# Moving group preparation from the end of a chunk to the start of the next, and splitting the top MLP into two interleaved steps

A Trainium2 kernel in raw Bass, reviewed for correctness before it was run.

## The reference

~~~python
import numpy as np
import jax
import jax.numpy as jnp
def _softmax(x, axis=-1):
    return jax.nn.softmax(x, axis=axis)
def _gelu(x):
    return jax.nn.gelu(x, approximate=True)
def _silu(x):
    return jax.nn.silu(x)
def _sigmoid(x):
    return jax.nn.sigmoid(x)
def _layernorm(x, axis=-1, eps=1e-05):
    m = jnp.mean(x, axis=axis, keepdims=True)
    v = jnp.var(x, axis=axis, keepdims=True)
    return (x - m) / jnp.sqrt(v + eps)
def _scatter_add(tgt, idx, src, axis=0):
    return tgt.at[idx].add(src)
def _segment_sum(src, seg, n):
    return jax.ops.segment_sum(src, seg, n)
kernel_name = 'mk_dlrm_tower_d1_rec_r8_9814b5'
def setup_inputs(seed: int=0):
    np.random.seed(seed)
    _w = jnp.asarray
    def _rec_inputs():
        import jax
        import jax.numpy as jnp
        _tk = jax.random.key(seed)
        dense_ctx = jax.random.normal(jax.random.fold_in(_tk, 190), (2048, 16), jnp.float32)
        ids = jnp.stack([jax.random.randint(jax.random.fold_in(_tk, 200 + f), (2048,), 0, v, jnp.int32) for f, v in enumerate([12500, 1250, 1000, 12500, 125000, 125000, 1000, 125000, 1250, 1000, 12500, 1250, 125000, 12500, 1250, 1000, 12500, 12500, 125000, 12500, 125000, 1000, 1000, 1000, 12500, 12500, 12500, 1250, 1000, 1000, 1000, 12500, 1000, 1250, 12500, 1000, 1000, 1250, 1000, 12500])], axis=1)
        tbl_0 = 0.05 * jax.random.normal(jax.random.fold_in(_tk, 500 + 0), (12500, 32), jnp.float32)
        tbl_1 = 0.05 * jax.random.normal(jax.random.fold_in(_tk, 500 + 1), (1250, 32), jnp.float32)
        tbl_2 = 0.05 * jax.random.normal(jax.random.fold_in(_tk, 500 + 2), (1000, 32), jnp.float32)
        tbl_3 = 0.05 * jax.random.normal(jax.random.fold_in(_tk, 500 + 3), (12500, 32), jnp.float32)
        tbl_4 = 0.05 * jax.random.normal(jax.random.fold_in(_tk, 500 + 4), (125000, 32), jnp.float32)
        tbl_5 = 0.05 * jax.random.normal(jax.random.fold_in(_tk, 500 + 5), (125000, 32), jnp.float32)
        tbl_6 = 0.05 * jax.random.normal(jax.random.fold_in(_tk, 500 + 6), (1000, 32), jnp.float32)
        tbl_7 = 0.05 * jax.random.normal(jax.random.fold_in(_tk, 500 + 7), (125000, 32), jnp.float32)
        tbl_8 = 0.05 * jax.random.normal(jax.random.fold_in(_tk, 500 + 8), (1250, 32), jnp.float32)
        tbl_9 = 0.05 * jax.random.normal(jax.random.fold_in(_tk, 500 + 9), (1000, 32), jnp.float32)
        tbl_10 = 0.05 * jax.random.normal(jax.random.fold_in(_tk, 500 + 10), (12500, 32), jnp.float32)
        tbl_11 = 0.05 * jax.random.normal(jax.random.fold_in(_tk, 500 + 11), (1250, 32), jnp.float32)
        tbl_12 = 0.05 * jax.random.normal(jax.random.fold_in(_tk, 500 + 12), (125000, 32), jnp.float32)
        tbl_13 = 0.05 * jax.random.normal(jax.random.fold_in(_tk, 500 + 13), (12500, 32), jnp.float32)
        tbl_14 = 0.05 * jax.random.normal(jax.random.fold_in(_tk, 500 + 14), (1250, 32), jnp.float32)
        tbl_15 = 0.05 * jax.random.normal(jax.random.fold_in(_tk, 500 + 15), (1000, 32), jnp.float32)
        tbl_16 = 0.05 * jax.random.normal(jax.random.fold_in(_tk, 500 + 16), (12500, 32), jnp.float32)
        tbl_17 = 0.05 * jax.random.normal(jax.random.fold_in(_tk, 500 + 17), (12500, 32), jnp.float32)
        tbl_18 = 0.05 * jax.random.normal(jax.random.fold_in(_tk, 500 + 18), (125000, 32), jnp.float32)
        tbl_19 = 0.05 * jax.random.normal(jax.random.fold_in(_tk, 500 + 19), (12500, 32), jnp.float32)
        tbl_20 = 0.05 * jax.random.normal(jax.random.fold_in(_tk, 500 + 20), (125000, 32), jnp.float32)
        tbl_21 = 0.05 * jax.random.normal(jax.random.fold_in(_tk, 500 + 21), (1000, 32), jnp.float32)
        tbl_22 = 0.05 * jax.random.normal(jax.random.fold_in(_tk, 500 + 22), (1000, 32), jnp.float32)
        tbl_23 = 0.05 * jax.random.normal(jax.random.fold_in(_tk, 500 + 23), (1000, 32), jnp.float32)
        tbl_24 = 0.05 * jax.random.normal(jax.random.fold_in(_tk, 500 + 24), (12500, 32), jnp.float32)
        tbl_25 = 0.05 * jax.random.normal(jax.random.fold_in(_tk, 500 + 25), (12500, 32), jnp.float32)
        tbl_26 = 0.05 * jax.random.normal(jax.random.fold_in(_tk, 500 + 26), (12500, 32), jnp.float32)
        tbl_27 = 0.05 * jax.random.normal(jax.random.fold_in(_tk, 500 + 27), (1250, 32), jnp.float32)
        tbl_28 = 0.05 * jax.random.normal(jax.random.fold_in(_tk, 500 + 28), (1000, 32), jnp.float32)
        tbl_29 = 0.05 * jax.random.normal(jax.random.fold_in(_tk, 500 + 29), (1000, 32), jnp.float32)
        tbl_30 = 0.05 * jax.random.normal(jax.random.fold_in(_tk, 500 + 30), (1000, 32), jnp.float32)
        tbl_31 = 0.05 * jax.random.normal(jax.random.fold_in(_tk, 500 + 31), (12500, 32), jnp.float32)
        tbl_32 = 0.05 * jax.random.normal(jax.random.fold_in(_tk, 500 + 32), (1000, 32), jnp.float32)
        tbl_33 = 0.05 * jax.random.normal(jax.random.fold_in(_tk, 500 + 33), (1250, 32), jnp.float32)
        tbl_34 = 0.05 * jax.random.normal(jax.random.fold_in(_tk, 500 + 34), (12500, 32), jnp.float32)
        tbl_35 = 0.05 * jax.random.normal(jax.random.fold_in(_tk, 500 + 35), (1000, 32), jnp.float32)
        tbl_36 = 0.05 * jax.random.normal(jax.random.fold_in(_tk, 500 + 36), (1000, 32), jnp.float32)
        tbl_37 = 0.05 * jax.random.normal(jax.random.fold_in(_tk, 500 + 37), (1250, 32), jnp.float32)
        tbl_38 = 0.05 * jax.random.normal(jax.random.fold_in(_tk, 500 + 38), (1000, 32), jnp.float32)
        tbl_39 = 0.05 * jax.random.normal(jax.random.fold_in(_tk, 500 + 39), (12500, 32), jnp.float32)
        _rk = jax.random.fold_in(_tk, 7)
        W_top1 = 0.0354441 * jax.random.normal(jax.random.fold_in(_tk, 801), (796, 512), jnp.float32)
        W_top2 = 0.0441942 * jax.random.normal(jax.random.fold_in(_tk, 802), (512, 256), jnp.float32)
        W_top3 = 0.0625 * jax.random.normal(jax.random.fold_in(_tk, 803), (256, 1), jnp.float32)
        b_top1 = jnp.zeros((512,), jnp.float32)
        b_top2 = jnp.zeros((256,), jnp.float32)
        return (dense_ctx, ids, tbl_0, tbl_1, tbl_2, tbl_3, tbl_4, tbl_5, tbl_6, tbl_7, tbl_8, tbl_9, tbl_10, tbl_11, tbl_12, tbl_13, tbl_14, tbl_15, tbl_16, tbl_17, tbl_18, tbl_19, tbl_20, tbl_21, tbl_22, tbl_23, tbl_24, tbl_25, tbl_26, tbl_27, tbl_28, tbl_29, tbl_30, tbl_31, tbl_32, tbl_33, tbl_34, tbl_35, tbl_36, tbl_37, tbl_38, tbl_39, W_top1, b_top1, W_top2, b_top2, W_top3)
    dense_ctx, ids, tbl_0, tbl_1, tbl_2, tbl_3, tbl_4, tbl_5, tbl_6, tbl_7, tbl_8, tbl_9, tbl_10, tbl_11, tbl_12, tbl_13, tbl_14, tbl_15, tbl_16, tbl_17, tbl_18, tbl_19, tbl_20, tbl_21, tbl_22, tbl_23, tbl_24, tbl_25, tbl_26, tbl_27, tbl_28, tbl_29, tbl_30, tbl_31, tbl_32, tbl_33, tbl_34, tbl_35, tbl_36, tbl_37, tbl_38, tbl_39, W_top1, b_top1, W_top2, b_top2, W_top3 = _rec_inputs()
    def _L0_rec_setup():
        import jax, jax.numpy as jnp
        import numpy as np
        NUM_FIELDS = 40
        _I_IDX, _J_IDX = np.triu_indices(NUM_FIELDS, k=1)
        key = jax.random.key(seed)
        k1, k2 = jax.random.split(key)
        batch, num_fields, embed_dim = (1024, NUM_FIELDS, 32)
        num_interactions = num_fields * (num_fields - 1) // 2
        embeddings = jax.random.normal(k1, (batch, num_fields, embed_dim), dtype=jnp.float32)
        W = jax.random.normal(k2, (num_interactions, embed_dim, embed_dim), dtype=jnp.float32)
        return {'embeddings': embeddings, 'W': W}
    _L0_rec_all = _L0_rec_setup()
    _L0_rec_in = {k: v for k, v in _L0_rec_all.items() if k in ('W',)}
    del _L0_rec_all
    return {'dense_ctx': dense_ctx, 'ids': ids, 'tbl_0': tbl_0, 'tbl_1': tbl_1, 'tbl_2': tbl_2, 'tbl_3': tbl_3, 'tbl_4': tbl_4, 'tbl_5': tbl_5, 'tbl_6': tbl_6, 'tbl_7': tbl_7, 'tbl_8': tbl_8, 'tbl_9': tbl_9, 'tbl_10': tbl_10, 'tbl_11': tbl_11, 'tbl_12': tbl_12, 'tbl_13': tbl_13, 'tbl_14': tbl_14, 'tbl_15': tbl_15, 'tbl_16': tbl_16, 'tbl_17': tbl_17, 'tbl_18': tbl_18, 'tbl_19': tbl_19, 'tbl_20': tbl_20, 'tbl_21': tbl_21, 'tbl_22': tbl_22, 'tbl_23': tbl_23, 'tbl_24': tbl_24, 'tbl_25': tbl_25, 'tbl_26': tbl_26, 'tbl_27': tbl_27, 'tbl_28': tbl_28, 'tbl_29': tbl_29, 'tbl_30': tbl_30, 'tbl_31': tbl_31, 'tbl_32': tbl_32, 'tbl_33': tbl_33, 'tbl_34': tbl_34, 'tbl_35': tbl_35, 'tbl_36': tbl_36, 'tbl_37': tbl_37, 'tbl_38': tbl_38, 'tbl_39': tbl_39, 'W_top1': W_top1, 'b_top1': b_top1, 'W_top2': W_top2, 'b_top2': b_top2, 'W_top3': W_top3, 'L0_rec_W': _L0_rec_in['W']}
def reference(dense_ctx, ids, tbl_0, tbl_1, tbl_2, tbl_3, tbl_4, tbl_5, tbl_6, tbl_7, tbl_8, tbl_9, tbl_10, tbl_11, tbl_12, tbl_13, tbl_14, tbl_15, tbl_16, tbl_17, tbl_18, tbl_19, tbl_20, tbl_21, tbl_22, tbl_23, tbl_24, tbl_25, tbl_26, tbl_27, tbl_28, tbl_29, tbl_30, tbl_31, tbl_32, tbl_33, tbl_34, tbl_35, tbl_36, tbl_37, tbl_38, tbl_39, W_top1, b_top1, W_top2, b_top2, W_top3, L0_rec_W):
    import jax
    import jax.numpy as jnp
    def _L0_rec_ref(embeddings, W):
        import jax, jax.numpy as jnp
        import numpy as np
        NUM_FIELDS = 40
        _I_IDX, _J_IDX = np.triu_indices(NUM_FIELDS, k=1)
        vi = embeddings[:, _I_IDX, :]
        vj = embeddings[:, _J_IDX, :]
        return jnp.einsum('bke,kef,bkf->bk', vi, W, vj)
    e = jnp.stack([tbl_0[ids[:, 0]], tbl_1[ids[:, 1]], tbl_2[ids[:, 2]], tbl_3[ids[:, 3]], tbl_4[ids[:, 4]], tbl_5[ids[:, 5]], tbl_6[ids[:, 6]], tbl_7[ids[:, 7]], tbl_8[ids[:, 8]], tbl_9[ids[:, 9]], tbl_10[ids[:, 10]], tbl_11[ids[:, 11]], tbl_12[ids[:, 12]], tbl_13[ids[:, 13]], tbl_14[ids[:, 14]], tbl_15[ids[:, 15]], tbl_16[ids[:, 16]], tbl_17[ids[:, 17]], tbl_18[ids[:, 18]], tbl_19[ids[:, 19]], tbl_20[ids[:, 20]], tbl_21[ids[:, 21]], tbl_22[ids[:, 22]], tbl_23[ids[:, 23]], tbl_24[ids[:, 24]], tbl_25[ids[:, 25]], tbl_26[ids[:, 26]], tbl_27[ids[:, 27]], tbl_28[ids[:, 28]], tbl_29[ids[:, 29]], tbl_30[ids[:, 30]], tbl_31[ids[:, 31]], tbl_32[ids[:, 32]], tbl_33[ids[:, 33]], tbl_34[ids[:, 34]], tbl_35[ids[:, 35]], tbl_36[ids[:, 36]], tbl_37[ids[:, 37]], tbl_38[ids[:, 38]], tbl_39[ids[:, 39]]], axis=1)
    z = _L0_rec_ref(e, L0_rec_W)
    z = z.reshape(z.shape[0], -1)
    h = jnp.concatenate([z, dense_ctx], axis=1)
    h = jnp.maximum(h @ W_top1 + b_top1, 0.0)
    h = jnp.maximum(h @ W_top2 + b_top2, 0.0)
    y = h @ W_top3
    return y
_drawn_inputs = setup_inputs
def setup_inputs(seed=0):
    import zlib
    import numpy as np
    out = dict(_drawn_inputs(seed))
    spreads = {'b_top1': (0.0, 0.1), 'b_top2': (0.0, 0.1)}
    factors = {}
    for name, (base, spread) in spreads.items():
        noise = np.random.default_rng([zlib.crc32(name.encode()), seed]).standard_normal(out[name].shape)
        drawn = base * np.exp(spread * noise) if base else spread * noise
        out[name] = jnp.asarray(drawn.astype(out[name].dtype))
    for name, factor in factors.items():
        out[name] = (out[name] * factor).astype(out[name].dtype)
    return out
~~~

## The kernel before

This version passed the check below.

~~~python
from contextlib import ExitStack
import concourse.bass as bass
from concourse import mybir
from concourse.alu_op_type import AluOpType as ALU
F32 = mybir.dt.float32
BF16 = mybir.dt.bfloat16
I32 = mybir.dt.int32
ACT = mybir.ActivationFunctionType
P = 128
FIELDS = 40
DIM = 32
PER = P // DIM
GROUPS = FIELDS // PER
BATCH = 2048
CHUNK = 512
CHUNKS = BATCH // CHUNK
BT = CHUNK // P
DENSE = 16
UNITS = GROUPS * GROUPS
TILES = 2 * UNITS
BATCH_TILES = 4
REDUCTIONS = TILES // BATCH_TILES
PER_BLOCK = P // (BATCH_TILES * PER)
ZBLOCKS = -(-REDUCTIONS // PER_BLOCK)
ZLAST = 2 * BATCH_TILES * PER
H1, H2 = 512, 256
M1, M2 = H1 // P, H2 // P
GATHER_RING = 5
T_RING = 3
STACK_RING = 5
PRODUCT_RING = 4
PIECE_UNITS = 20
PIECES = UNITS // PIECE_UNITS
HCOLS = P * PIECE_UNITS
PCOLS = 2 * HCOLS
WCOLS = PCOLS // PER
X_TILE = ((0, 0), (1, 0), (2, 0), (3, 2))
Y_TILE = ((0, 3), (1, 1), (2, 1), (3, 1))
FIRST_PREPARED = (0, 0, 1, 4, 9, 16, 25, 36, 49, 63)
PREPARED = (5, 14, 24, 34, 45, 58)
AHEAD = (84, 87, 91, 96)
MLP_BEHIND = 4
def main_tile(u, half):
    piece, at = divmod(u, PIECE_UNITS)
    return (2 * piece + half) * PIECE_UNITS + at
def unit_of(u):
    n = int(u ** 0.5)
    k = u - n * n
    g = GROUPS - 1 - n
    return n, g, GROUPS - 1 - k // 2, k % 2
def t_slot(u, first):
    return (u if first or u >= MLP_BEHIND else u + 1) % T_RING
def chunk_order(first, last):
    before = {u: [] for u in range(UNITS + 1)}
    def prepare(at, dc, n):
        for i, part in enumerate(("turn", "rest", "low")):
            before[at + i].append((part, dc, n))
    if first:
        before[0] += [("split", 0), ("split", 1), ("spread", 0)]
        for n, at in enumerate(FIRST_PREPARED):
            for part in ("turn", "rest", "low"):
                before[at].append((part, 0, n))
            if n + 1 < PIECES:
                before[at].append(("spread", n + 1))
            if n + 2 < PIECES:
                before[at].append(("split", n + 2))
    else:
        for n, at in enumerate(PREPARED, 4):
            prepare(at, 0, n)
    if not last:
        for n, at in enumerate(AHEAD):
            prepare(at, 1, n)
    order = []
    for u in range(UNITS):
        order += before[u]
        order.append(("unit", u))
        if u % 2 == 1 and u >= 3:
            order.append(("sum", 0, (u - 3) // 2))
        if u % (2 * PER_BLOCK) == 1 and u > 1:
            order.append(("zout", 0, u // (2 * PER_BLOCK) - 1))
        if not first:
            if u == 1:
                order += [("sum", -1, REDUCTIONS - 1), ("zout", -1, ZBLOCKS - 1)]
            if u == MLP_BEHIND - 1:
                order.append(("mlp", -1))
    order += before[UNITS]
    if last:
        order += [("sum", 0, REDUCTIONS - 1), ("zout", 0, ZBLOCKS - 1), ("mlp", 0)]
    return order
def tower(nc, dense_t, ids, tables, w_pairs, w1, b1, w2, b2, w3, select, ident, out):
    with ExitStack() as ctx:
        def sb(name, shape, dt):
            return ctx.enter_context(nc.sbuf_tensor(name, shape, dt))
        def ps(name, shape):
            return ctx.enter_context(nc.psum_tensor(name, shape, F32))
        def sem(name):
            return ctx.enter_context(nc.semaphore(name))
        w_main = sb("w_main", [P, TILES * P], BF16)
        w_fine = sb("w_fine", [P, UNITS * P], BF16)
        stack_main = sb("stack_main", [P, STACK_RING, PER, CHUNK], BF16)
        stack_fine = sb("stack_fine", [P, STACK_RING, PER // 2, CHUNK], BF16)
        gathered = sb("gathered", [P, GATHER_RING, BT, P], F32)
        emb = sb("emb", [P, GROUPS, CHUNK], F32)
        parts = sb("parts", [P, 2, 3, CHUNK], BF16)
        rest = sb("rest", [P, CHUNK], F32)
        prod = sb("prod", [P, 2 * PRODUCT_RING, CHUNK], F32)
        z = sb("z", [P, ZBLOCKS, CHUNK], F32)
        w1_sb = sb("w1_sb", [P, ZBLOCKS, H1], F32)
        w2_sb = sb("w2_sb", [P, M1, H2], F32)
        w3_sb = sb("w3_sb", [P, M2], F32)
        b1_sb = sb("b1_sb", [P, M1], F32)
        b2_sb = sb("b2_sb", [P, M2], F32)
        sel = sb("sel", [P, PER_BLOCK, DIM], F32)
        ident_sb = sb("ident_sb", [P, P], F32)
        idx = sb("idx", [P, 2, BT, FIELDS // 2], I32)
        shared = sb("shared", [P, (M1 + M2) * CHUNK], F32)
        w_raw = [shared[:, WCOLS * i:WCOLS * (i + 1)] for i in range(2)]
        flat_z = z[:, :, :].rearrange("p k b -> p (k b)")
        w_rest = [flat_z[:, WCOLS * i:WCOLS * (i + 1)] for i in range(2)]
        w_parts = [free[:, 0:3 * WCOLS].rearrange("p (k n) -> p k n", k=3)
                   for free in (stack_main[:, 3:5].rearrange("p s q b -> p (s q b)"), w_main[:, PCOLS * (PIECES - 1):])]
        h1 = shared[:, 0:M1 * CHUNK].rearrange("p (m n) -> p m n", m=M1)
        h2 = shared[:, M1 * CHUNK:(M1 + M2) * CHUNK].rearrange("p (m n) -> p m n", m=M2)
        t_ps = ps("t_ps", [P, 2 * T_RING, CHUNK])
        turn_ps = ps("turn_ps", [P, CHUNK])
        z_ps = ps("z_ps", [P, CHUNK])
        w_dram = nc.dram_tensor("w_scratch", [PIECES, 3, DIM, PCOLS], BF16).ap()
        parts_dram = nc.dram_tensor("parts_scratch", [2, 3, PER, DIM, CHUNK], BF16).ap()
        consts_loaded = sem("consts_loaded")
        ident_loaded = sem("ident_loaded")
        idx_loaded = [sem(f"idx_loaded{i}") for i in range(2)]
        gather_done = [sem(f"gather_done{i}") for i in range(GATHER_RING)]
        turned = sem("turned")
        high_ready = sem("high_ready")
        rest_ready = sem("rest_ready")
        middle_ready = sem("middle_ready")
        low_ready = sem("low_ready")
        parts_stored = [sem(f"parts_stored{i}") for i in range(2)]
        stacked = [sem(f"stacked{i}") for i in range(STACK_RING)]
        t_ready = sem("t_ready")
        p_ready = sem("p_ready")
        summed = sem("summed")
        z_out = sem("z_out")
        dense_loaded = sem("dense_loaded")
        raw_loaded = [sem(f"raw_loaded{i}") for i in range(2)]
        w_high = sem("w_high")
        w_rest_ready = sem("w_rest_ready")
        w_middle = sem("w_middle")
        w_low = sem("w_low")
        w_stored = [sem(f"w_stored{i}") for i in range(2)]
        w_loaded = [sem(f"w_loaded{i}") for i in range(PIECES)]
        h1_ready = sem("h1_ready")
        a1_ready = sem("a1_ready")
        h2_ready = sem("h2_ready")
        a2_ready = sem("a2_ready")
        y_ready = sem("y_ready")
        y_copied = sem("y_copied")
        y_stored = sem("y_stored")
        passed = [sem("passed_sp"), sem("passed_pool")]
        N_CONST = 6
        def wait(eng, s, value):
            if not (isinstance(value, int) and value <= 0):
                eng.wait_ge(s, value)
        def wait_alone(eng, s, value):
            wait(eng, s, value)
            if not isinstance(value, int):
                eng.sem_inc(passed[0] if eng is nc.sync else passed[1], 1)
        def mlp_banks(units):
            slots = [t_slot(u, False) for u in range(units - T_RING, units)]
            return [2 * slot + half for slot in slots for half in range(2)]
        def chunks(eng, body):
            body(0, chunk_order(True, False))
            with eng.Fori(1, CHUNKS - 1) as c:
                body(c, chunk_order(False, False))
            body(CHUNKS - 1, chunk_order(False, True))
        block = ctx.enter_context(nc.Block())
        @block.sync
        def _(sp):
            def load_raw(k):
                wait(sp, w_rest_ready, k - 1)
                sp.dma_start(w_raw[k % 2], w_pairs[k]).then_inc(raw_loaded[k % 2], 16)
            def store_piece(k):
                sp.wait_ge(w_low, k + 1)
                sp.dma_start(w_dram[k].rearrange("s e (q n) -> (e q) s n", q=PER),
                             w_parts[k % 2]).then_inc(w_stored[k % 2], 16)
                if k + 2 < PIECES:
                    load_raw(k + 2)
            def spread_piece(k):
                sp.wait_ge(w_stored[k % 2], 16 * (k // 2 + 1))
                for s, part in enumerate((0, 0, 1, 1)):
                    sp.dma_start(w_main[DIM * s:DIM * (s + 1), PCOLS * k:PCOLS * (k + 1)],
                                 w_dram[k, part]).then_inc(w_loaded[k], 16)
                for half in range(2):
                    for s, part in enumerate((0, 2)):
                        row = 64 * half + DIM * s
                        sp.dma_start(w_fine[row:row + DIM, HCOLS * k:HCOLS * (k + 1)],
                                     w_dram[k, part, :, HCOLS * half:HCOLS * (half + 1)]).then_inc(w_loaded[k], 16)
            def load_idx(c, half):
                lo = (1 - half) * (FIELDS // 2)
                sp.dma_start(idx[:, half], ids[c, :, :, lo:lo + FIELDS // 2]).then_inc(idx_loaded[half], 16)
            def stack(c, n):
                ring, par = n % STACK_RING, n % 2
                wait_alone(sp, low_ready, c * GROUPS + (n + 1))
                m = n - 2
                if m >= 0 or not isinstance(c, int) or c > 0:
                    cc, mm = (c, m) if m >= 0 else (c - 1, m + GROUPS)
                    wait_alone(sp, stacked[mm % STACK_RING], cc * 256 + 128 * (mm // STACK_RING + 1))
                sp.dma_start(parts_dram[par].rearrange("k q e b -> (q e) k b"),
                             parts[:, par]).then_inc(parts_stored[par], 16)
                wait_alone(sp, parts_stored[par], c * 80 + 16 * (n // 2 + 1))
                if n >= STACK_RING:
                    wait_alone(sp, t_ready, c * UNITS + (n - STACK_RING + 1) ** 2)
                else:
                    wait_alone(sp, t_ready, (c - 1) * UNITS + (n + STACK_RING + 1) ** 2)
                for s, k in enumerate((0, 1, 0, 1)):
                    sp.dma_start(stack_main[DIM * s:DIM * (s + 1), ring],
                                 parts_dram[par, k].rearrange("q e b -> e q b")).then_inc(stacked[ring], 16)
                for half in range(2):
                    src = parts_dram[par].rearrange("k (v h) e b -> k h e v b", h=2)
                    for s, k in enumerate((2, 0)):
                        row = 64 * half + DIM * s
                        sp.dma_start(stack_fine[row:row + DIM, ring], src[k, half]).then_inc(stacked[ring], 16)
            load_idx(0, 0)
            sp.dma_start(ident_sb[:, :], ident).then_inc(ident_loaded, 16)
            load_raw(0)
            load_raw(1)
            load_idx(0, 1)
            sp.dma_start(sel[:, :, :], select).then_inc(consts_loaded, 16)
            sp.dma_start(w1_sb[:, :, :], w1).then_inc(consts_loaded, 16)
            sp.dma_start(w2_sb[:, :, :], w2).then_inc(consts_loaded, 16)
            sp.dma_start(w3_sb[:, :], w3).then_inc(consts_loaded, 16)
            sp.dma_start(b1_sb[:, :], b1).then_inc(consts_loaded, 16)
            sp.dma_start(b2_sb[:, :], b2).then_inc(consts_loaded, 16)
            def body(c, order):
                for step, *a in order:
                    if step == "split":
                        store_piece(a[0])
                    elif step == "spread":
                        spread_piece(a[0])
                    if step == "low":
                        dc, n = a
                        stack(c + dc, n)
                        if dc == 1 and n == 0:
                            load_idx(c + 1, 1)
                        if dc == 0 and n == 5:
                            wait_alone(sp, h1_ready, c * M1)
                            sp.dma_start(z[ZLAST:ZLAST + DENSE, ZBLOCKS - 1, :],
                                         dense_t[c]).then_inc(dense_loaded, 16)
                            if ("turn", 1, 0) in order:
                                load_idx(c + 1, 0)
            chunks(sp, body)
        @block.gpsimd
        def _(pool):
            def gather(c, n):
                g, ring, half = GROUPS - 1 - n, n % GATHER_RING, n // GATHER_RING
                if n % GATHER_RING == 0:
                    wait_alone(pool, idx_loaded[half], c * 16 + 16)
                wait_alone(pool, turned, c * GROUPS + (n - GATHER_RING + 1))
                for t in range(BT):
                    for q in range(PER):
                        f = PER * g + q
                        col = f - (1 - half) * (FIELDS // 2)
                        nc.gpsimd.indirect_dma_start(
                            gathered[:, ring, t, DIM * q:DIM * (q + 1)], None, tables[f],
                            bass.IndirectOffsetOnAxis(ap=idx[:, half, t, col:col + 1], axis=0),
                        ).then_inc(gather_done[ring], 16)
            for n in range(GROUPS):
                gather(0, n)
            with pool.Fori(1, CHUNKS) as c:
                for n in range(GROUPS):
                    gather(c, n)
        @block.tensor
        def _(pe):
            def turn(c, n):
                ring = n % GATHER_RING
                uses = 2 if GROUPS == 2 * GATHER_RING else 1
                pe.wait_ge(gather_done[ring], c * (uses * 256) + 256 * (n // GATHER_RING + 1))
                wait(pe, high_ready, c * GROUPS + n)
                for t in range(BT):
                    last = nc.tensor.transpose(turn_ps[:, P * t:P * (t + 1)],
                                               gathered[:, ring, t, :], ident_sb[:, :])
                last.then_inc(turned, 1)
            def main(out_ap, u, half, cols, ring, q):
                at = P * main_tile(u, half)
                nc.tensor.matmul(out_ap, w_main[:, at + cols.start:at + cols.stop],
                                 stack_main[:, ring, q, :], start=True, stop=False)
            def fine(out_ap, u, half, cols, ring, q):
                rows = slice(64 * half, 64 * half + 64)
                return nc.tensor.matmul(out_ap, w_fine[rows, P * u + cols.start:P * u + cols.stop],
                                        stack_fine[rows, ring, q // 2, :], start=False, stop=True)
            def unit(c, u, first):
                n, g, h, v = unit_of(u)
                ring, slot = n % STACK_RING, 2 * t_slot(u, first)
                if u == n * n:
                    pe.wait_ge(stacked[ring], c * 256 + 128 * (n // STACK_RING + 1))
                if first and u % PIECE_UNITS == 0:
                    pe.wait_ge(w_loaded[u // PIECE_UNITS], 128)
                if first or u < MLP_BEHIND or u >= MLP_BEHIND + T_RING:
                    wait(pe, p_ready, c * UNITS + (u - T_RING + 1))
                elif u == MLP_BEHIND + 1:
                    pe.wait_ge(y_copied, c)
                if h != g:
                    for half in range(2):
                        main(t_ps[:, slot + half, :], u, half, slice(0, P), ring, 2 * v + half)
                    for half in range(2):
                        last = fine(t_ps[:, slot + half, :], u, half, slice(0, P), ring, 2 * v + half)
                else:
                    for half, blocks in enumerate((X_TILE, Y_TILE)):
                        for p, q in blocks:
                            cols = slice(DIM * p, DIM * (p + 1))
                            main(t_ps[cols, slot + half, :], u, half, cols, ring, q)
                        for p, q in blocks:
                            cols = slice(DIM * p, DIM * (p + 1))
                            last = fine(t_ps[cols, slot + half, :], u, half, cols, ring, q)
                last.then_inc(t_ready, 1)
            def sum_pairs(c, b):
                if b == 0:
                    pe.wait_ge(consts_loaded, 16 * N_CONST)
                k, r = b // PER_BLOCK, b % PER_BLOCK
                pe.wait_ge(p_ready, c * UNITS + (2 * b + 2))
                if r == 0:
                    wait(pe, z_out, c * ZBLOCKS + k)
                for j in range(BATCH_TILES):
                    at = (BATCH_TILES * b + j) % (2 * PRODUCT_RING)
                    if k < ZBLOCKS - 1:
                        rows, which, start, stop = slice(DIM * j, DIM * (j + 1)), r, r == 0, r == PER_BLOCK - 1
                    else:
                        which = BATCH_TILES * r + j
                        rows, start, stop = slice(0, DIM), which == 0, which == PER_BLOCK - 1
                    last = nc.tensor.matmul(z_ps[rows, :], sel[:, which, :], prod[:, at, :],
                                            start=start, stop=stop)
                last.then_inc(summed, 1)
            def mlp(c, units, banks):
                pe.wait_ge(dense_loaded, c * 16 + 16)
                for k in range(ZBLOCKS):
                    rows = P if k < ZBLOCKS - 1 else ZLAST + DENSE
                    if k in (0, ZBLOCKS - 2, ZBLOCKS - 1):
                        pe.wait_ge(z_out, c * ZBLOCKS + max(k + 1, ZBLOCKS - 2))
                    for m in range(M1):
                        if k == 0 and m % 2 == 0:
                            pe.wait_ge(p_ready, units + (m // 2 - 2))
                        last = nc.tensor.matmul(t_ps[:, banks[m], :], w1_sb[0:rows, k, P * m:P * (m + 1)],
                                                z[0:rows, k, :], start=(k == 0), stop=(k == ZBLOCKS - 1))
                        if k == ZBLOCKS - 1:
                            last.then_inc(h1_ready, 1)
                pe.wait_ge(p_ready, units)
                for k in range(M1):
                    pe.wait_ge(a1_ready, c * M1 + (k + 1))
                    for m in range(M2):
                        last = nc.tensor.matmul(t_ps[:, banks[M1 + m], :], w2_sb[:, k, P * m:P * (m + 1)], h1[:, k, :],
                                                start=(k == 0), stop=(k == M1 - 1))
                        if k == M1 - 1:
                            last.then_inc(h2_ready, 1)
                for k in range(M2):
                    pe.wait_ge(a2_ready, c * M2 + (k + 1))
                    last = nc.tensor.matmul(t_ps[0:1, banks[0], :], w3_sb[:, k:k + 1], h2[:, k, :],
                                            start=(k == 0), stop=(k == M2 - 1))
                last.then_inc(y_ready, 1)
            pe.wait_ge(ident_loaded, 16)
            def body(c, order):
                for step, *a in order:
                    if step == "turn":
                        turn(c + a[0], a[1])
                    elif step == "unit":
                        unit(c, a[0], isinstance(c, int) and c == 0)
                    elif step == "sum":
                        sum_pairs(c + a[0], a[1])
                    elif step == "mlp":
                        units = UNITS if a[0] == 0 else MLP_BEHIND
                        mlp(c + a[0], c * UNITS + units, mlp_banks(units))
            chunks(pe, body)
        @block.scalar
        def _(act):
            def high(c, n):
                g = GROUPS - 1 - n
                act.wait_ge(turned, c * GROUPS + (n + 1))
                wait(act, p_ready, (c - 1) * UNITS + min(83 + 2 * n, UNITS))
                nc.scalar.copy(emb[:, g, :], turn_ps[:, :])
                wait(act, parts_stored[n % 2], c * 80 + 16 * (n // 2))
                nc.scalar.copy(parts[:, n % 2, 0, :], turn_ps[:, :]).then_inc(high_ready, 1)
            def middle(c, n):
                act.wait_ge(rest_ready, c * GROUPS + (n + 1))
                nc.scalar.copy(parts[:, n % 2, 1, :], rest[:, :]).then_inc(middle_ready, 1)
            def w_high_of(k):
                act.wait_ge(raw_loaded[k % 2], 16 * (k // 2 + 1))
                wait(act, w_stored[k % 2], 16 * (k // 2))
                nc.scalar.copy(w_parts[k % 2][:, 0, :], w_raw[k % 2]).then_inc(w_high, 1)
            def w_middle_of(k):
                act.wait_ge(w_rest_ready, k + 1)
                nc.scalar.copy(w_parts[k % 2][:, 1, :], w_rest[k % 2]).then_inc(w_middle, 1)
            def zout(c, k):
                act.wait_ge(summed, c * REDUCTIONS + min(PER_BLOCK * (k + 1), REDUCTIONS))
                if k == 0:
                    wait(act, h1_ready, c * M1)
                rows = ZLAST if k == ZBLOCKS - 1 else P
                nc.scalar.copy(z[0:rows, k, :], z_ps[0:rows, :]).then_inc(z_out, 1)
            def mlp(c, banks):
                act.wait_ge(consts_loaded, 16 * N_CONST)
                for m in range(M1):
                    act.wait_ge(h1_ready, c * M1 + (m + 1))
                    if m == 0:
                        wait(act, y_stored, c * 16)
                    nc.scalar.activation(h1[:, m, :], t_ps[:, banks[m], :], ACT.Relu,
                                         bias=b1_sb[:, m:m + 1]).then_inc(a1_ready, 1)
                for m in range(M2):
                    act.wait_ge(h2_ready, c * M2 + (m + 1))
                    nc.scalar.activation(h2[:, m, :], t_ps[:, banks[M1 + m], :], ACT.Relu,
                                         bias=b2_sb[:, m:m + 1]).then_inc(a2_ready, 1)
                act.wait_ge(y_ready, c + 1)
                nc.scalar.copy(h1[0:1, 0, :], t_ps[0:1, banks[0], :]).then_inc(y_copied, 1)
                act.wait_ge(y_copied, c + 1)
                act.dma_start(out[c], h1[0:1, 0, :]).then_inc(y_stored, 16)
            def body(c, order):
                for step, *a in order:
                    if step == "turn":
                        high(c + a[0], a[1])
                    elif step == "rest":
                        middle(c + a[0], a[1])
                    elif step == "split":
                        w_high_of(a[0])
                        w_middle_of(a[0])
                    elif step == "zout":
                        zout(c + a[0], a[1])
                    elif step == "mlp":
                        mlp(c + a[0], mlp_banks(UNITS if a[0] == 0 else MLP_BEHIND))
            chunks(act, body)
            act.wait_ge(y_stored, 16 * CHUNKS)
        @block.vector
        def _(dve):
            def rest_of(c, n):
                g = GROUPS - 1 - n
                dve.wait_ge(high_ready, c * GROUPS + (n + 1))
                wait(dve, low_ready, c * GROUPS + n)
                nc.vector.tensor_tensor(rest[:, :], emb[:, g, :], parts[:, n % 2, 0, :],
                                        ALU.subtract).then_inc(rest_ready, 1)
            def low_of(c, n):
                dve.wait_ge(middle_ready, c * GROUPS + (n + 1))
                nc.vector.tensor_tensor(parts[:, n % 2, 2, :], rest[:, :], parts[:, n % 2, 1, :],
                                        ALU.subtract).then_inc(low_ready, 1)
            def w_rest_of(k):
                dve.wait_ge(w_high, k + 1)
                wait(dve, w_low, k - 1)
                nc.vector.tensor_tensor(w_rest[k % 2], w_raw[k % 2], w_parts[k % 2][:, 0, :],
                                        ALU.subtract).then_inc(w_rest_ready, 1)
            def w_low_of(k):
                dve.wait_ge(w_middle, k + 1)
                nc.vector.tensor_tensor(w_parts[k % 2][:, 2, :], w_rest[k % 2], w_parts[k % 2][:, 1, :],
                                        ALU.subtract).then_inc(w_low, 1)
            def unit(c, u):
                _, _, h, _ = unit_of(u)
                dve.wait_ge(t_ready, c * UNITS + (u + 1))
                if u % 2 == 0:
                    wait(dve, summed, c * REDUCTIONS + (u // 2 - 1))
                slot, at = 2 * t_slot(u, isinstance(c, int) and c == 0), 2 * (u % PRODUCT_RING)
                second = emb[:, h:h + 1, :].broadcast_to([P, 2, CHUNK])
                nc.vector.tensor_tensor(prod[:, at:at + 2, :], t_ps[:, slot:slot + 2, :], second,
                                        ALU.mult).then_inc(p_ready, 1)
            def body(c, order):
                for step, *a in order:
                    if step == "rest":
                        rest_of(c + a[0], a[1])
                    elif step == "low":
                        low_of(c + a[0], a[1])
                    elif step == "split":
                        w_rest_of(a[0])
                        w_low_of(a[0])
                    elif step == "unit":
                        unit(c, a[0])
            chunks(dve, body)
def pair_number(i, j):
    return i * FIELDS - i * (i + 1) // 2 + (j - i - 1)
def tile_pairs():
    tiles = []
    for u in range(UNITS):
        _, g, h, v = unit_of(u)
        f, s = PER * g, PER * h
        if h != g:
            for half in range(2):
                i = f + 2 * v + half
                tiles.append([(pair_number(i, s + p), False) for p in range(PER)])
        else:
            tiles.append([None, (pair_number(f, f + 1), False), (pair_number(f, f + 2), False),
                          (pair_number(f + 2, f + 3), False)])
            tiles.append([(pair_number(f, f + 3), True), None, (pair_number(f + 1, f + 2), False),
                          (pair_number(f + 1, f + 3), False)])
    return tiles
def z_row(t, p):
    block, t = divmod(t, BATCH_TILES * PER_BLOCK)
    if block < ZBLOCKS - 1:
        return block, DIM * (t % BATCH_TILES) + PER * (t // BATCH_TILES) + p
    return block, PER * t + p
def kernel(**inputs):
    import numpy as np
    import concourse.bacc as bacc
    from concourse.bass_utils import run_bass_kernel_spmd
    a = {k: np.asarray(v) for k, v in inputs.items()}
    pairs = a["L0_rec_W"]
    turned = pairs.transpose(0, 2, 1)
    w_pairs = np.zeros((PIECES, DIM, TILES // PIECES, PER, DIM), np.float32)
    w1 = np.zeros((P, ZBLOCKS, H1), np.float32)
    for t, blocks in enumerate(tile_pairs()):
        piece, at = divmod(main_tile(t // 2, t % 2), TILES // PIECES)
        for p, what in enumerate(blocks):
            if what is None:
                continue
            k, is_turned = what
            w_pairs[piece, :, at, p, :] = turned[k] if is_turned else pairs[k]
            block, row = z_row(t, p)
            w1[row, block] = a["W_top1"][k]
    w1[ZLAST:ZLAST + DENSE, ZBLOCKS - 1] = a["W_top1"][-DENSE:]
    select = np.zeros((P, PER_BLOCK, DIM), np.float32)
    for r in range(PER_BLOCK):
        for p in range(PER):
            select[DIM * p:DIM * (p + 1), r, PER * r + p] = 1.0
    arrays = {
        "dense_t": np.ascontiguousarray(a["dense_ctx"].reshape(CHUNKS, CHUNK, DENSE).transpose(0, 2, 1)),
        "ids": np.ascontiguousarray(a["ids"].reshape(CHUNKS, BT, P, FIELDS).transpose(0, 2, 1, 3)),
        "w_pairs": w_pairs.reshape(PIECES, P, WCOLS),
        "w1": w1,
        "b1": np.ascontiguousarray(a["b_top1"].reshape(M1, P).T),
        "w2": np.ascontiguousarray(a["W_top2"].reshape(M1, P, H2).transpose(1, 0, 2)),
        "b2": np.ascontiguousarray(a["b_top2"].reshape(M2, P).T),
        "w3": np.ascontiguousarray(a["W_top3"].reshape(M2, P).T),
        "select": select,
        "ident": np.eye(P, dtype=np.float32),
    }
    for f in range(FIELDS):
        arrays[f"tbl_{f}"] = np.ascontiguousarray(a[f"tbl_{f}"])
    nc = bacc.Bacc("TRN2", target_bir_lowering=False, num_devices=1)
    aps = {k: nc.dram_tensor(k, v.shape, mybir.dt.from_np(v.dtype), kind="ExternalInput").ap()
           for k, v in arrays.items()}
    out = nc.dram_tensor("y", (CHUNKS, 1, CHUNK), F32, kind="ExternalOutput").ap()
    tower(nc, aps["dense_t"], aps["ids"], [aps[f"tbl_{f}"] for f in range(FIELDS)], aps["w_pairs"], aps["w1"],
          aps["b1"], aps["w2"], aps["b2"], aps["w3"], aps["select"], aps["ident"], out)
    r = run_bass_kernel_spmd(nc, [arrays], core_ids=[0])
    return r.results[0]["y"].reshape(BATCH, 1)
~~~

## The change

The change shortens the tail of each chunk by preparing only two groups of the next chunk ahead of time instead of four. The other two are prepared at the start of the chunk that uses them. The MLP of the previous chunk is split into `layer1` and `layers23`, and the preparation of group 3 is placed between them, so that TensorE has transposes to do while ScalarE applies the first ReLU. The arithmetic, buffers and semaphores stay as they were.

~~~diff
--- before.py
+++ after.py
@@ -36,10 +36,10 @@
 WCOLS = PCOLS // PER
 X_TILE = ((0, 0), (1, 0), (2, 0), (3, 2))
 Y_TILE = ((0, 3), (1, 1), (2, 1), (3, 1))
 FIRST_PREPARED = (0, 0, 1, 4, 9, 16, 25, 36, 49, 63)
-PREPARED = (5, 14, 24, 34, 45, 58)
-AHEAD = (84, 87, 91, 96)
+PREPARED = (2, 4, 5, 14, 24, 34, 45, 58)
+AHEAD = (84, 92)
 MLP_BEHIND = 4
 def main_tile(u, half):
     piece, at = divmod(u, PIECE_UNITS)
     return (2 * piece + half) * PIECE_UNITS + at
@@ -64,10 +64,11 @@
                 before[at].append(("spread", n + 1))
             if n + 2 < PIECES:
                 before[at].append(("split", n + 2))
     else:
-        for n, at in enumerate(PREPARED, 4):
-            prepare(at, 0, n)
+        for n, at in enumerate(PREPARED, len(AHEAD)):
+            if at != MLP_BEHIND:
+                prepare(at, 0, n)
     if not last:
         for n, at in enumerate(AHEAD):
             prepare(at, 1, n)
     order = []
@@ -81,12 +82,13 @@
         if not first:
             if u == 1:
                 order += [("sum", -1, REDUCTIONS - 1), ("zout", -1, ZBLOCKS - 1)]
             if u == MLP_BEHIND - 1:
-                order.append(("mlp", -1))
+                n = len(AHEAD) + PREPARED.index(MLP_BEHIND)
+                order += [("layer1", -1), ("turn", 0, n), ("rest", 0, n), ("low", 0, n), ("layers23", -1)]
     order += before[UNITS]
     if last:
-        order += [("sum", 0, REDUCTIONS - 1), ("zout", 0, ZBLOCKS - 1), ("mlp", 0)]
+        order += [("sum", 0, REDUCTIONS - 1), ("zout", 0, ZBLOCKS - 1), ("layer1", 0), ("layers23", 0)]
     return order
 def tower(nc, dense_t, ids, tables, w_pairs, w1, b1, w2, b2, w3, select, ident, out):
     with ExitStack() as ctx:
         def sb(name, shape, dt):
@@ -329,9 +331,9 @@
                         rows, start, stop = slice(0, DIM), which == 0, which == PER_BLOCK - 1
                     last = nc.tensor.matmul(z_ps[rows, :], sel[:, which, :], prod[:, at, :],
                                             start=start, stop=stop)
                 last.then_inc(summed, 1)
-            def mlp(c, units, banks):
+            def layer1(c, units, banks):
                 pe.wait_ge(dense_loaded, c * 16 + 16)
                 for k in range(ZBLOCKS):
                     rows = P if k < ZBLOCKS - 1 else ZLAST + DENSE
                     if k in (0, ZBLOCKS - 2, ZBLOCKS - 1):
@@ -342,8 +344,9 @@
                         last = nc.tensor.matmul(t_ps[:, banks[m], :], w1_sb[0:rows, k, P * m:P * (m + 1)],
                                                 z[0:rows, k, :], start=(k == 0), stop=(k == ZBLOCKS - 1))
                         if k == ZBLOCKS - 1:
                             last.then_inc(h1_ready, 1)
+            def layers23(c, units, banks):
                 pe.wait_ge(p_ready, units)
                 for k in range(M1):
                     pe.wait_ge(a1_ready, c * M1 + (k + 1))
                     for m in range(M2):
@@ -364,11 +367,12 @@
                     elif step == "unit":
                         unit(c, a[0], isinstance(c, int) and c == 0)
                     elif step == "sum":
                         sum_pairs(c + a[0], a[1])
-                    elif step == "mlp":
+                    elif step in ("layer1", "layers23"):
                         units = UNITS if a[0] == 0 else MLP_BEHIND
-                        mlp(c + a[0], c * UNITS + units, mlp_banks(units))
+                        layers = layer1 if step == "layer1" else layers23
+                        layers(c + a[0], c * UNITS + units, mlp_banks(units))
             chunks(pe, body)
         @block.scalar
         def _(act):
             def high(c, n):
@@ -393,16 +397,17 @@
                 if k == 0:
                     wait(act, h1_ready, c * M1)
                 rows = ZLAST if k == ZBLOCKS - 1 else P
                 nc.scalar.copy(z[0:rows, k, :], z_ps[0:rows, :]).then_inc(z_out, 1)
-            def mlp(c, banks):
+            def layer1(c, banks):
                 act.wait_ge(consts_loaded, 16 * N_CONST)
                 for m in range(M1):
                     act.wait_ge(h1_ready, c * M1 + (m + 1))
                     if m == 0:
                         wait(act, y_stored, c * 16)
                     nc.scalar.activation(h1[:, m, :], t_ps[:, banks[m], :], ACT.Relu,
                                          bias=b1_sb[:, m:m + 1]).then_inc(a1_ready, 1)
+            def layers23(c, banks):
                 for m in range(M2):
                     act.wait_ge(h2_ready, c * M2 + (m + 1))
                     nc.scalar.activation(h2[:, m, :], t_ps[:, banks[M1 + m], :], ACT.Relu,
                                          bias=b2_sb[:, m:m + 1]).then_inc(a2_ready, 1)
@@ -420,10 +425,11 @@
                         w_high_of(a[0])
                         w_middle_of(a[0])
                     elif step == "zout":
                         zout(c + a[0], a[1])
-                    elif step == "mlp":
-                        mlp(c + a[0], mlp_banks(UNITS if a[0] == 0 else MLP_BEHIND))
+                    elif step in ("layer1", "layers23"):
+                        layers = layer1 if step == "layer1" else layers23
+                        layers(c + a[0], mlp_banks(UNITS if a[0] == 0 else MLP_BEHIND))
             chunks(act, body)
             act.wait_ge(y_stored, 16 * CHUNKS)
         @block.vector
         def _(dve):
~~~

## The check

The check is the build for the chip, then a run in the instruction-level simulator with its race detector on. The run must end, and the outputs must be finite and agree with the reference within bounds. The ways it can end:

A. it passes
B. a data race: two accesses to the same memory (SBUF, PSUM or DRAM) that nothing orders, a PSUM bank conflict among them
C. a semaphore race: a wait that different increments can meet, or an increment or clear that is not ordered with a wait and can change what the wait sees
D. deadlock or hang: instructions wait on each other for ever, whether the build finds the cycle, the simulator stops, or the run times out
E. NaN or inf turns up in an output or on the way
F. wrong values: finite, but they differ from the reference by more than the check allows
G. a read of memory that was never written or still holds another tile's data, or an access out of bounds
H. the build refuses the kernel: no space, an operand or instruction that the hardware rules do not allow, or a check of the builder such as low-precision accumulation
I. the chip stops the program with an error

## The review, before the run

**Step order in chunks 1 to 3.** This is the riskiest part, because SP, TensorE, ScalarE and VectorE all walk the list that `chunk_order` returns. `len(AHEAD)` is 2, so `enumerate(PREPARED, len(AHEAD))` gives n=2 at 2, n=3 at 4 (skipped by `if at != MLP_BEHIND`), n=4 at 5, and so on.

`prepare(2, 0, 2)` puts turn 2 in `before[2]`, rest 2 in `before[3]` and low 2 in `before[4]`. Group 3 is appended whole while u=3 is handled: `order += [("layer1", -1), ("turn", 0, n), ("rest", 0, n), ("low", 0, n), ("layers23", -1)]`. `before[4]` is added only when the loop reaches u=4.

The list therefore reads: turn 2, unit 2, rest 2, unit 3, sum 0, layer1, turn 3, rest 3, low 3, layers23, **low 2**, unit 4. Low 2 comes after rest 3 and low 3.

**VectorE on that order, c=1.**
- `low_ready` has received 10 increments from chunk 0 and 2 from the ahead groups, so it stands at 12.
- DVE runs `rest_of(1,2)`, whose wait is for 12, and then unit 3.
- It then reaches `rest_of(1,3)`. `high_ready` reaches 14, so the first wait passes.
- The next wait is `wait(dve, low_ready, c * GROUPS + n)`, which is for 13.
- The only source of the 13th increment is `low_of(1,2)`, the next preparation step after this one in DVE's own stream apart from `low_of(1,3)`. `low_of(1,3)` also sits behind the wait.
- `middle_ready` is already 13, so low 2 could run; only program order holds it back.

The wait itself is needed: `rest` is a single buffer that `low_of(1,2)` still has to read.

**The other engines at that point.**
- ScalarE finishes `layer1` and `high(1,3)`, then stays in `middle(1,3)` waiting for `rest_ready` 14 against 13. It never reaches its `layers23`.
- TensorE passes `p_ready` 104 and the layer-2 matmuls, then waits for `a2_ready` 1.
- SP meets low 3 first and stays in `stack(1,3)` at `low_ready` 14.
- Pool stops before the gather of group 9, which needs `turned` 15 against 14.

No engine can raise `low_ready`. The old schedule kept every group's three parts in group order, because AHEAD and PREPARED both went through `prepare` with increasing positions.

**Checked and found safe up to that point.**
- Chunk 0 uses `FIRST_PREPARED`, which is unchanged. Ahead groups at 84 and 92 have their lows at 86 and 94, in order.
- `emb[:, 7, :]` is overwritten by `high(1,2)` after `p_ready` ≥ 87. Its last reader in chunk 0 is unit 86 (n=9, k=5), so the bound is exact.
- `parts[:, 0]`: `high(1,2)` waits for `parts_stored[0]` ≥ 96, which is the store of group 0.
- `turn_ps`: `turn(1,2)` and `turn(1,3)` wait for `high_ready` 12 and 13, after both copies out of the bank.
- `idx` halves: half 0 is reloaded after low 5 and half 1 after the next chunk's low 0, both after the gathers that read them.
- T banks: `mlp_banks(4)` is still [4,5,0,1,2,3]. The waits of units 4 to 6 are unchanged, and `layer1` and `layers23` keep the old semaphore counts.
- `h1`/`h2`: the `y_stored` wait stays in ScalarE's `layer1`, before the first write.
- The split closures take the right arguments on both engines. Shapes, dtypes and numerics are untouched, so nothing new faces the build.

**Least trusted place:** the `MLP_BEHIND - 1` insertion against `before[4]`, which still holds low 2. DVE then waits on an increment from its own later instruction. The build need not notice; the simulator should stop in chunk 1.

Chances: A 2%, B 2%, C 1%, D 93%, E 0%, F 1%, G 0%, H 1%, I 0%.

Forecast: D.

## The result

The version deadlocked.

~~~text
DeadlockException: Deadlock detected!
simulate(): machine quiescent with 13 timeline(s) still parked — deadlock:
  core 0 I-1623: parked on SemWait { wait: SyncWait { sync_type: semaphore, id: 109, ant_name: Some("turned"), wait_mode: sem_ge_reg, wait_value: None, wait_reg: Some("Pool_tmp_1620") }, receive_overhead_ns: 8 }
  core 0 I-2817: parked on DeviceAcquire { device: Engine { engine: PE, component: WAIT_STAGE }, role: OTHER, parts: DeviceParts { mask: 65535, mode: 0 } }
  core 0 I-2817: parked on SemWait { wait: SyncWait { sync_type: semaphore, id: 142, ant_name: Some("a2_ready"), wait_mode: sem_ge_reg, wait_value: None, wait_reg: Some("PE_tmp_2814") }, receive_overhead_ns: 29 }
  core 0 I-2819: parked on DeviceAcquire { device: Engine { engine: PE, component: WAIT_STAGE }, role: OTHER, parts: DeviceParts { mask: 65535, mode: 0 } }
  core 0 I-286: parked on SemWait { wait: SyncWait { sync_type: semaphore, id: 113, ant_name: Some("low_ready"), wait_mode: sem_ge_reg, wait_value: None, wait_reg: Some("SP_tmp_283") }, receive_overhead_ns: 0 }
  core 0 I-5140: parked on SemWait { wait: SyncWait { sync_type: semaphore, id: 111, ant_name: Some("rest_ready"), wait_mode: sem_ge_reg, wait_value: None, wait_reg: Some("Activation_tmp_5130") }, receive_overhead_ns: 8 }
  core 0 I-5776: parked on SemWait { wait: SyncWait { sync_type: semaphore, id: 113, ant_name: Some("low_ready"), wait_mode: sem_ge_reg, wait_value: None, wait_reg: Some("DVE_tmp_5761") }, receive_overhead_ns: 7 }
  core 0 I-5778: parked on DeviceAcquire { device: Engine { engine: DVE, component: WAIT_STAGE }, role: OTHER, parts: DeviceParts { mask: 65535, mode: 0 } }
  core 0 I-5780: parked on DeviceAcquire { device: Engine { engine: DVE, component: WAIT_STAGE }, role: OTHER, parts: DeviceParts { mask: 65535, mode: 0 } }
  core 0 I-5782: parked on DeviceAcquire { device: Engine { engine: DVE, component: WAIT_STAGE }, role: OTHER, parts: DeviceParts { mask: 65535, mode: 0 } }
  core 0 I-6703: parked on DeviceAcquire { device: Engine { engine: Activation, component: WAIT_STAGE }, role: OTHER, parts: DeviceParts { mask: 65535, mode: 0 } }
  Core 0: DVE waits for an instruction of its own.
  The program has branches, so an instruction said to be still to come may never run.
  Core 0: DVE is stuck at I-5776 (TensorTensor, kernel.py:440): low_ready (Sem113) is 12 and must be >= 13. DVE I-5778 (TensorTensor, kernel.py:444) would add 1, but comes 1 instruction after this wait, on the same engine; 17 more instructions would add to it.
[cut]
~~~

## The repair

A later version passed the same check. Against the failing version:

~~~diff
--- before.py
+++ after.py
@@ -37,7 +37,7 @@
 X_TILE = ((0, 0), (1, 0), (2, 0), (3, 2))
 Y_TILE = ((0, 3), (1, 1), (2, 1), (3, 1))
 FIRST_PREPARED = (0, 0, 1, 4, 9, 16, 25, 36, 49, 63)
-PREPARED = (2, 4, 5, 14, 24, 34, 45, 58)
+PREPARED = (1, 4, 5, 14, 24, 34, 45, 58)
 AHEAD = (84, 92)
 MLP_BEHIND = 4
 def main_tile(u, half):
~~~

## Why

The fault is a step order built in `chunk_order`. `PREPARED = (2, 4, 5, 14, 24, 34, 45, 58)` with `enumerate(PREPARED, len(AHEAD))` gives group 2 position 2 and group 3 position 4. `prepare(2, 0, 2)` spreads group 2 over three places: turn in `before[2]`, rest in `before[3]`, low in `before[4]`.

Group 3 is skipped by `if at != MLP_BEHIND`. It is appended whole while u = 3 is handled: `order += [("layer1", -1), ("turn", 0, n), ("rest", 0, n), ("low", 0, n), ("layers23", -1)]`. `before[4]` joins the list only when u reaches 4. The order is therefore rest 2, unit 3, sum 0, layer1, turn 3, rest 3, low 3, layers23, low 2, unit 4.

In DVE's stream the waiter, `rest_of` for group 3, comes first. After it come `low_of` for group 3, then `low_of` for group 2, then unit 4. The waiter holds `wait(dve, low_ready, c * GROUPS + n)`. Before it, `low_ready` has 10 increments from chunk 0 and 2 from the two ahead groups, so it stands at 12. With c = 1 and n = 3 the wait asks for 13.

Every instruction that raises `low_ready` is a `low_of` on DVE, and all that remain lie behind the wait. The tool says the same: "low_ready (Sem113) is 12 and must be >= 13", and I-5778 "comes 1 instruction after this wait, on the same engine". By code order I-5778 is `low_of` for group 3. A semaphore only counts, so an increment from any of them would have met the wait, but none can start.

The 13 also places the stop. `c * GROUPS + n` equals 13 only for c = 1, n = 3, which is the first trip of `Fori`.

The other parked engines follow from this:
- ScalarE waits in `middle` for `rest_ready`, so it never reaches `layers23`.
- TensorE waits there for `a2_ready`.
- SP waits for `low_ready` in `stack` of group 3.
- Pool waits for `turned`, because TensorE turns no further group.

The repair changes one number, the first entry of `PREPARED` from 2 to 1. Group 2 now has its turn in `before[1]`, its rest in `before[2]` and its low in `before[3]`. `before[3]` is emitted before the insertion that follows unit 3 and sum 0. The order becomes rest 2, unit 2, low 2, unit 3, sum 0, layer1, turn 3, rest 3, low 3, layers23. `low_of` for group 2 brings the count to 13 ahead of the wait that needs it. `PREPARED.index(MLP_BEHIND)` is still 1, so group 3 stays the inserted one.

This cures the fault; it does not silence the check. The wait stays in place. `rest` is one buffer, and in the failing order, without the wait, group 3 would have overwritten it before `low_of` for group 2 had read it (not run).

The repaired version keeps `AHEAD = (84, 92)`, the split into `layer1` and `layers23`, and the placing of group 3 between them, and it passed. Those parts do not deadlock on their own; the fault was the overlap of group 2's three-step spread with the whole insertion.

The output does not print the register values of the waits on SP, Pool, ScalarE and TensorE, and its end is cut. The values for those engines come from the code. Chunks 2 and 3 use the same early order but were never reached.

## On a chip

A chip would very likely hang here as well, though this was not run on one: the increment DVE waits for comes only from later instructions in its own stream. The Trainium skill's "TensorE: Matmul & The Clock Gate" says the VectorE queue is strict FIFO, and "Debugging Trainium Hangs" names unsatisfiable semaphore waits as a cause of hangs.

## The review in hindsight

The review was right in letter and cause. The deciding step was writing out the list as the engines walk it, "rest 3, low 3, layers23, **low 2**, unit 4", and then putting numbers on it: 12 held, 13 needed, and the lows of both groups behind the wait on the same engine. The run shows exactly that pair of values and the same engine.

Its account of the others also fits the parked list: ScalarE on `rest_ready`, TensorE on `a2_ready`, SP on `low_ready`, Pool on `turned`. The particular wait values it gives for these four engines are not printed in the output shown.

One sentence is loose: "The only source of the 13th increment is `low_of(1,2)`". The semaphore counts without regard to group, and the tool's first candidate, I-5778, is by code order `low_of` for group 3. The review does add that this one too sits behind the wait, so the conclusion is unaffected.

## What to carry to other kernels

When a schedule spreads one item's stages over several slots and a change inserts another item's stages as a block, write out the merged list around the insertion and check that each stage still runs in item order. A wait for "the n-th increment so far" assumes that order; on an in-order engine, an increment that comes only from that engine's own later instructions can never arrive. Where such a wait protects a single buffer, restore the order as the passing version did, and keep the wait.
